# A change to a kernel

A Trainium2 kernel in raw Bass for eight cores. Each change is traced through the code before it is run; then its result is given, and at the end why.

## The inputs

From the reference program:

~~~python
kernel_name = 'mk_prb_d2_jaxref_r4_139f95'
~~~

The reference program's inputs, by name, type and shape, before any split over the cores:

~~~text
L0_attn_x: float32 [4, 1024, 256]
L0_attn_W_qkv: float32 [256, 768]
L0_attn_b_qkv: float32 [768]
L0_attn_W_out: float32 [256, 256]
L0_attn_b_out: float32 [256]
L0_ffn_Wq: float32 [256, 256]
L0_ffn_routers: float32 [255, 256]
L0_ffn_leaf_keys: float32 [256, 256]
L0_ffn_leaf_values: float32 [256, 256]
L0_ffn_Wout_w: float32 [256, 256]
L0_ffn_Wout_b: float32 [256]
L1_attn_W_kqv: float32 [256, 768]
L1_attn_b_kqv: float32 [768]
L1_attn_W_o: float32 [256, 256]
L1_attn_b_o: float32 [256]
L1_ffn_router_w: float32 [256, 8]
L1_ffn_gate_w: float32 [8, 256, 256]
L1_ffn_up_w: float32 [8, 256, 256]
L1_ffn_down_w: float32 [8, 256, 256]
L1_ffn_shared_gate_w: float32 [256, 512]
L1_ffn_shared_up_w: float32 [256, 512]
L1_ffn_shared_down_w: float32 [512, 256]
~~~

## The kernel

This version passes the check below. Parts that the changes do not touch are left out, as marked.

~~~python
from contextlib import ExitStack
import concourse.bass as bass
from concourse import mybir
F32 = mybir.dt.float32
BF16 = mybir.dt.bfloat16
F32R = mybir.dt.float32r
ACT = mybir.ActivationFunctionType
ALU = mybir.AluOpType
AX = mybir.AxisListType
P = 128
B, T, D = 4, 1024, 256
CORES = 8
PER_SEQ = CORES // B
TB = T // P
OWN = TB // PER_SEQ
C = OWN * P
KD = D // P
H, DK = 16, 16
NODE, DEPTH = 255, 8
E, ES = 8, 2
EA = E + ES
FF = 256
EPS = 1e-5
SCALE = 1.0 / DK ** 0.5
NEG = -1.0e30
LOWEST = -3.0e38
G4 = 4
NG = H // G4
RUNS = [(3, 0, 0), (2, 0, 1), (1, 0, 2)]
PART_AT = ((0, 1, 2), (2, 1, 0))
ROWS = sum(n for n, _, _ in RUNS) * DK
MAXR = 3
TG = 8
GT = P // TG
Q4 = 4
UT = P // Q4
CH = 2
NCH = TB // CH
CT_ = CH * P
ROWS_0 = ROWS + TG
MX = GT * MAXR
ROWS_1 = ROWS + MAXR + OWN
KQ_UNITS = [(0, 0), (2, 0), (0, 1), (1, 0), (3, 0), (1, 1)]
A_UNITS = [(hh, i, part) for hh in range(G4) for i in range(OWN) for part in range((2 * (i + 1) * P + C - 1) // C)]
NU = len(A_UNITS)
NQ = 2 * EA
SHARED = 2 * ES
D_LAG = 3
WW = 3
NHS, NHR = 3, 3
GU = 3
ACC, CTX_BANK = 3, 5
OUT_BANK = 6
BANKS_ALONE, BANKS_BESIDE, BANKS_LAST, BANKS_END = (4, 5, 6, 7, 0, 1, 2, 3), (5, 6, 7), (4, 6, 7), (4,)
class Steps:
    def __init__(self, eng, sem):
        self.eng, self.sem, self.n = eng, sem, 0
    def did(self, instruction):
        instruction.then_inc(self.sem, 1)
        self.n += 1
        self.eng.wait_ge(self.sem, self.n)
def spread(main, other):
    merged, k = [], 0
    for i, item in enumerate(main):
        merged += [item] * (item is not None)
        upto = len(other) * (i + 1) // len(main)
        merged += other[k:upto]
        k = upto
    return merged
def key_tile(j):
    return 2 * (j % OWN) + j // OWN
def a_width(i, part):
    return min(C, 2 * (i + 1) * P - part * C)
def slot(i):
    order = []
    def of(kind, j, quads=False):
        if 0 <= j < TB:
            order.extend([(kind, 0, Q4 * j + b) for b in range(Q4)] if quads else [(kind, 0, j)])
    chunk = i // CH + (2 if i % CH else 1)
    odd, even = ((i % CH == p) * (chunk < NCH) for p in (1, 0))
    tiles, sides = range(CH * chunk, CH * (chunk + 1)), (2 * chunk, 2 * chunk + 1)
    of("max0", i, True)
    of("norm1", i - 3)
    of("neg0", i)
    of("exp0", i - 1, True)
    order += [("norm0", 0, j) for j in tiles] * odd
    of("ctx0", i - 2)
    of("leafT0", i - 1)
    of("llow0", i - 1)
    order += [("qk0", 0, u) for u in sides] * even
    of("clow0", i - 2)
    if i + 1 >= TB - CH:
        of("stack0", i + 1)
    of("vg0", i + 1)
    of("turn1", i - 3)
    order += [("turn0", 0, j) for j in tiles] * odd
    of("pv0", i - 1)
    of("cload0", i - 1)
    order += [("split0", 0, u) for u in sides] * even + [("low0", 0, j) for j in tiles] * odd
    of("low1", i - 3)
    of("out0", i - 2)
    of("add0", i - 2)
    of("negT0", i)
    of("stats1", i - 2)
    of("tree0", i + 1)
    of("vload0", i + 1)
    if CH <= i + CH < TB - CH:
        of("stack0", i + CH)
    return order
def expert_order():
    order = []
    for q in range(NQ + D_LAG):
        for e, lag in (("G", 0), ("X", 1), ("U", 0), ("D", D_LAG), ("M", 0)):
            if 0 <= q - lag < NQ:
                order.append((e, 0, q - lag))
        if q in (0, 1):
            order.append((("route", "routeT")[q], 0, 0))
        n, odd = divmod(q - D_LAG - 1 + 2 * WW, 2)
        if not odd and WW <= n < EA:
            order += [("WH", 0, n), ("WL", 0, n)]
        elif odd and WW <= n + 1 and n + 2 < EA:
            order.append(("wload", 0, n + 2))
    return order + [("YE", 0, 0)]
def keys_order():
    order = [e for u in range(len(KQ_UNITS)) for e in [("KQ", 0, u)] + [("KS", 0, u - 1)] * (u > 0)]
    order += [("V", 0, 0), ("KS", 0, len(KQ_UNITS) - 1)]
    return order + [("V", 0, j) for j in range(1, TB)]
def find_max(g):
    order, of_head = [], NU // G4
    for u in range(NU):
        hh, k = divmod(u, of_head)
        order.append(("A", g, u))
        if k == 2 and hh > 0:
            order.append(("NT", g, hh - 1))
        if k == of_head - 1:
            order.append(("N", g, hh))
    return order + [("NT", g, G4 - 1)]
LEAD = 8
OUTPUT = [[("O1", 0, 0), ("O2", 0, 0)], [], [("O3", 0, 0)], [("O4", 0, n) for n in range(OWN)]]
LOAD = (45, 45, 36, 36, 25, 25, 15, 15)
def attention_order():
    steps = [(g, t) for g in range(NG) for t in range(TB)]
    maxima = [e for g in range(1, NG) for e in find_max(g)]
    per_group, at = len(maxima) // (NG - 1), LEAD
    order, end = [("S0", 0, 0), ("S1", 0, 0)] + [("YT", 0, j) for j in range(OWN)], []
    for k, (g, t) in enumerate(steps):
        upto = min(len(maxima), LEAD + per_group * g + per_group * sum(LOAD[:t + 1]) // sum(LOAD))
        found, at = maxima[at:upto], max(at, upto)
        cut = [len(found) * m // 4 for m in range(5)]
        main = [(e, *steps[k + 1]) for e in ("S0", "S1") if k + 1 < len(steps)] + [("PV", g, t)]
        to = order if g < NG - 1 else end
        for m in range(4):
            to += found[cut[m]:cut[m + 1]] + main[m:m + 1]
        if t == 1 and g > 0:
            to.append(("CT", g - 1, 0))
        if t == TB - 1:
            to.append(("CE", g, 0))
        if g == NG - 1 and 2 <= t < 2 + len(OUTPUT):
            to += OUTPUT[t - 2]
    end += [("CT", NG - 1, 0), ("O1", 0, 1), ("O2", 0, 1), ("O3", 0, 1)] + [("O4", 0, OWN + n) for n in range(OWN)]
    return order, end
def orders():
    first = range(CH)
    enter = lambda tiles: [(e, 0, j) for e in ("norm0", "turn0") for j in tiles]
    low = lambda tiles: [("low0", 0, j) for j in tiles]
    alone = enter(first) + [("weights0", 0, 0)] + low(first) + [("weights0", 0, 1)]
    alone += [("qk0", 0, 0), ("qk0", 0, 1), ("split0", 0, 0), ("split0", 0, 1), ("weights0", 0, 2)] + [("stack0", 0, j) for j in first]
    alone += [("vg0", 0, 0), ("tree0", 0, 0), ("vload0", 0, 0), ("stats0", 0, 1)] + enter(range(CH, 2 * CH)) + low(range(CH, 2 * CH))
    for i in range(OWN + 2):
        alone += slot(i) + ([("wload0", 0, 0)], [], [("wload", 0, 0)], [("wload", 0, 1)], [], [])[i]
        if i >= WW:
            n = i - WW
            alone += [("wload", 0, n + 1)] * (n > 0) + [("WH", 0, n), ("WL", 0, n)]
    alone.insert(alone.index(("exp0", 0, Q4)), ("weights0", 0, 3))
    rest = [e for i in range(OWN + 2, TB + 3) for event in slot(i)
            for e in [event] + [None] * (3 if i > TB and event[0] in ("ctx0", "clow0", "add0", "norm1", "turn1") else 0)]
    cut = rest.index(("low1", 0, OWN - 1)) + 7
    alone += rest[:cut] + [("logits", 0, 0)]
    beside = rest[cut:]
    experts, end = expert_order(), 5
    lead = find_max(1)[:LEAD]
    beside = spread(beside + keys_order() + find_max(0), experts[:-end]) + spread(lead, experts[-end:])
    return alone, beside, *attention_order()
ALONE, BESIDE, LAST, END = orders()
ORDER = ALONE + BESIDE + LAST + END
LAST_READ = {"turn0": "xlow_ready", "qk0": "qk_whole", "vg0": "tanh_done", "max0": "m0_maxed", "negT0": "nr0_ready",
             "exp0": "e0_ready", "pv0": "c0_evac", "leafT0": "llow_ready", "out0": "x2_done",
             "turn1": "blow_ready1", "logits": "lg_evac", "routeT": "cmbT_ready", "KQ": "kq_evac", "V": "v_evac",
             "A": "a_maxed", "NT": "nr_ready", "YT": "y_added", "CT": "cn_done", "O1": "wolow_ready"}
PER_GROUP = {"A": NU, "NT": G4, "CT": 1}
KEPT = {("G", 0, 0): [0], ("U", 0, 0): [1], ("G", 0, 1): [2], ("D", 0, 0): range(ACC, ACC + KD), ("PV", 0, 0): [CTX_BANK],
        ("O3", 0, 0): [OUT_BANK, OUT_BANK + 1]}
def share_banks():
    bank, before, last = {}, {}, {}
    for part, ring in ((ALONE, BANKS_ALONE), (BESIDE, BANKS_BESIDE), (LAST, BANKS_LAST), (END, BANKS_END)):
        turn = 0
        for event in part:
            if event[0] in LAST_READ:
                bank[event] = ring[turn % len(ring)]
                turn += 1
                before[event] = [last[bank[event]]] if bank[event] in last else []
                last[bank[event]] = event
            elif event in KEPT:
                before[event] = [last[n] for n in KEPT[event] if n in last]
    return bank, before
BANK, BANK_BEFORE = share_banks()
def build(nc, x, rows, w_qkv, b_qkv, w_out, b_out0, wq, routersT, leafT, woutT, wout_b, w_kqv, b_kqv, b_cols, w_o,
          b_o, router_w, w_gate, w_up, w_down, out):
    ctx = ExitStack()
    with ctx:
        def sb(name, shape, dt=F32):
            return ctx.enter_context(nc.sbuf_tensor(name, shape, dt))
# ... lines 213 to 241 left out
        LG = sb("LG", [P, OWN, E])
        LP = sb("LP", [P, OWN, E])
        CMB = sb("CMB", [P, OWN, E])
# ... lines 245 to 248 left out
        AREA = 40224
        base = nc.sbuf_base
        arena = sb("arena", [P, AREA])
        free, pieces = [0], []
        def take(shape, dt=F32, rows=P):
            words = 1
            for n in shape:
                words *= n
            if dt == BF16:
                words //= 2
            pieces.append(nc.alloc_sbuf_tensor_at(f"piece{len(pieces)}", [rows, *shape], dt, offset=base + 4 * free[0]))
            free[0] += (words + 7) // 8 * 8
            assert free[0] <= AREA, free[0]
            return pieces[-1][(slice(None),) * (1 + len(shape))]
        w0_r = take([2, KD, 3 * D], F32R)
        rq_r, wout_r, lw_r = (take([2, KD, D], F32R) for _ in range(3))
        KS0, QS0 = [take([CH, Q4, H, UT], BF16)], [take([CH, Q4, H, UT], BF16)]
        XF0 = [take([CH, Q4, KD, UT]) for _ in range(2)]
        parts0 = [take([CH, Q4, 3, KD, UT], BF16) for _ in range(2)]
        V0 = [take([GT, 32]) for _ in range(2)]
        nrT = [take([P], BF16) for _ in range(2)]
        Vt = [take([H, DK]) for _ in range(2)]
# ... lines 271 to 278 left out
        experts_at = free[0]
        free[0] = 0
        partsK = take([KD, 3, T], BF16)
        partsQ = take([KD, 3, C], BF16)
        KS = [take([G4, T], BF16) for _ in range(2)]
        QS = [take([G4, C], BF16) for _ in range(2)]
        vaug = take([TB, H, 32])
        XF = [take([C]) for _ in range(2)]
        assert free[0] <= experts_at
        free[0] = experts_at
# ... lines 289 to 295 left out
        HS = [take([C]) for _ in range(NHS)]
        HR = [take([2, C], F32R) for _ in range(NHR)]
        end_at = free[0]
        free[0] = staging_at
        wout_s, wo_s = (take([KD, D]) for _ in range(2))
        wq_s, rT_s, lT_s, wwT_s = (take([KD, D]) for _ in range(4))
        w0_s = take([KD, 3 * D])
        free[0] = end_at - KD * 3 * D
        w1_s = take([KD, 3 * D])
        free[0] = experts_at + (WW - 1) * 2 * KD * 3 * FF
        braw = take([5 * D], rows=1)
        blow = take([4 * D], F32R, rows=1)
        free[0] = hidden_at
        KS0.append(take([CH, Q4, H, UT], BF16))
        QS0.append(take([CH, Q4, H, UT], BF16))
        assert free[0] <= end_at - KD * 3 * D
        free[0] = experts_at
        KS += [take([G4, T], BF16) for _ in range(2)]
        QS += [take([G4, C], BF16) for _ in range(2)]
        PT = [take([G4, C]) for _ in range(2)]
        ctxN = take([OWN, D])
        CA = take([C])
        cT = [take([2, C], F32R) for _ in range(KD)]
        YT = take([KD, C])
        assert free[0] <= end_at
        PS = ctx.enter_context(nc.psum_tensor("PS", [P, 8, C], F32))
        scr_rows = nc.dram_tensor("scr_rows", rows.shape, BF16).ap()
        scr_qk0 = nc.dram_tensor("scr_qk0", (NCH, 2, CH, Q4, 3, DK, H // KD, KD, UT), BF16).ap()
        scr_v0 = nc.dram_tensor("scr_v0", (TB, H, TG, GT, DK), F32).ap()
        scr_c0 = nc.dram_tensor("scr_c0", (TB, Q4, 2 * KD, DK // KD, H, P // Q4), F32).ap()
        scr_k = nc.dram_tensor("scr_k", (KD, 3, DK, H // KD, T), BF16).ap()
        scr_q = nc.dram_tensor("scr_q", (KD, 3, DK, H // KD, C), BF16).ap()
        scr_cmb = nc.dram_tensor("scr_cmb", (E, C), F32).ap()
        scr_own = nc.dram_tensor("scr_own", (2, TG, UT), BF16).ap()
# ... lines 330 to 335 left out
        s = {name: ctx.enter_context(nc.semaphore(name)) for name in (
            "folds_loaded bcols_loaded x0_loaded x1_loaded others_loaded w0_loaded wv_loaded w_loaded rows_stored own_stored "
            "own_loaded rows_copied1 rows_copied2 const_done zeros_ready pick_ready fold_done high_done low_done "
            "rest_done brow_loaded bsum_ready blow_ready bias_ready consts_ready ones_ready raw0 raw1 ehigh_done elow_done "
            "d_step p_step "
            "var_ready rstd_ready xn_ready xT_done xhigh_ready xlow_ready qk_done qk_whole qk_evac split_ready "
            "partsq_stored partsk_stored stacked0 stacked1 stacked2 stacked3 stacked4 stacked5 stacked6 stacked7 proj_done v0_ready tanh_done gate_ready "
# ... lines 343 to 356 left out
        def bank_reads(event):
            return [(s[LAST_READ[kind]], g * PER_GROUP.get(kind, 0) + n + 1) for kind, g, n in BANK_BEFORE.get(event, ())]
        def buffer0(j):
            return 1 if j // CH == 1 else 0
        LAST_IN_PLACE = {j: max((b for b in range(j) if (buffer0(b), b % CH) == (buffer0(j), j % CH)), default=None) for j in range(TB)}
        STACK_DMAS = 2 * len(RUNS)
        def tokens(j, n=P):
            return slice(j % OWN * P, j % OWN * P + n)
        def quad_columns(stack_, rows_, u, c):
            j, b = divmod(u, Q4)
            return stack_[buffer0(j)][0:rows_, j % CH, c, :, :].rearrange("p h (t b) -> p b (h t)", b=Q4)[:, b, :]
        def key_columns(part, half_):
            return part.rearrange("p (s c t) -> p s c t", c=2, t=P)[:, :, half_, :]
# ... lines 370 to 377 left out
        def _(sp):
# ... lines 379 to 381 left out
            def load_expert(e):
                if e >= 2:
                    sp.wait_ge(s["elow_done"], e - 1)
                for o, w in enumerate((w_gate, w_up, w_down)):
                    sp.dma_start(raw[e % 2][:, :, o * FF:(o + 1) * FF], wv(w[e])).then_inc(raw_loaded[e % 2], 16)
            def load_runs(dst, keys, part, sem):
                at = 0
                for n, q_part, k_part in RUNS:
                    sp.dma_start(dst[at * DK:(at + n) * DK, :, :], part(k_part if keys else q_part, n)).then_inc(sem, 16)
                    at += n
            def copy_rows(j, sem):
                for stack_ in (QS0, KS0):
                    place, first = (stack_[b][ROWS:ROWS_0, k, :, :, :].rearrange("p c h t -> p (c h t)")
                                    for b, k in ((buffer0(j), j % CH), (0, 0)))
                    sp.dma_start(place, first).then_inc(sem, 16)
            sp.dma_start(xs[:, 0:CH, :], xv[:, 0:CH, :]).then_inc(s["x0_loaded"], 16)
            sp.dma_start(w0_s[:, :, 0:2 * D], wv(w_qkv)[:, :, 0:2 * D]).then_inc(s["w0_loaded"], 16)
# ... lines 399 to 401 left out
            for dst, src in ((wq_s, wq), (rT_s, routersT), (lT_s, leafT), (wwT_s, woutT)):
                sp.dma_start(dst, wv(src)).then_inc(s["folds_loaded"], 16)
            for o, src in ((BV0, row(b_qkv)[:, 2 * D:3 * D]), (BOUT, row(b_out0)), (4 * D, row(wout_b)),
                           (BV, row(b_kqv)[:, 2 * D:3 * D]), (BO, row(b_o))):
                sp.dma_start(braw[:, o:o + D], src).then_inc(s["brow_loaded"], 16)
            sp.wait_ge(s["own_stored"], 2 * 16)
            for stack_, src in ((QS0, rows_q0), (KS0, rows_k0)):
                to = stack_[0][ROWS:ROWS_0, 0, :, :, :].rearrange("p c h t -> p (c h) t")
                sp.dma_start(to, src.unsqueeze(1).to_broadcast([TG, Q4 * H, UT])).then_inc(s["own_loaded"], 16)
            sp.dma_start(xs[:, OWN:TB, :], xv[:, OWN:TB, :]).then_inc(s["others_loaded"], 16)
            for kind, g, n in ORDER:
                if kind == "split0":
                    ch, side = divmod(n, 2)
                    sp.wait_ge(s["split_ready"], n + 1)
                    sp.dma_start(scr_qk0[ch, side].rearrange("j c a d h b t -> (d h) (j c a) (b t)"),
                                 parts0[side].rearrange("p j c a b t -> p (j c a) (b t)")).then_inc(s[("partsq_stored", "partsk_stored")[side]], 16)
                elif kind == "stack0":
                    ch, j = divmod(n, CH)
                    buf = buffer0(n)
                    sp.wait_ge(s["partsq_stored"], 16 * (ch + 1))
                    sp.wait_ge(s["partsk_stored"], 16 * (ch + 1))
                    if ch == 1:
                        sp.wait_ge(s["low_done"], 2)
                    elif ch > 1:
                        sp.wait_ge(s["e0_scored"], Q4 * (LAST_IN_PLACE[n] + 1))
                    for dst, side in ((KS0[buf], 1), (QS0[buf], 0)):
# ... lines 428 to 430 left out
                        sp.wait_ge(s["own_loaded"], 2 * 16)
                        copy_rows(1, s["rows_copied1"])
                    elif n == 1:
                        sp.wait_ge(s["low_done"], 2)
                        for to in range(CH, 2 * CH):
                            copy_rows(to, s["rows_copied2"])
                elif kind == "vg0":
                    sp.wait_ge(s["v0_ready"], n + 1)
                    sp.dma_start(scr_v0[n].rearrange("g t c d -> (t c) g d"), Vt[n % 2]).then_inc(v0_stored[n % 2], 16)
                elif kind == "vload0":
                    sp.wait_ge(s["ones_ready"], 2)
                    sp.wait_ge(v0_stored[n % 2], 16 * (n // 2 + 1))
                    if n >= 2:
# ... lines 444 to 464 left out
                elif kind == "KS" and n in (3, 4) or kind == "YE":
                    for g_ in {3: (0,), 4: (1,), 0: (2, 3)}[n]:
                        sp.wait_ge(s["parts_stored"], 32 * (1 if g_ < 2 else 2))
                        if g_ == 0:
                            sp.wait_ge(s["rows_stored"], 16)
# ... lines 470 to 482 left out
        def _(pool):
            G = nc.gpsimd
            step = Steps(pool, s["p_step"])
            for side in range(2):
                own = flat_in[side * K0 + MAXR * P:(side + 1) * K0].rearrange("(r t g) -> r t g", t=TG, g=GT)
                G.dma_start(scr_own[side].rearrange("r (t b) -> r t b", b=Q4), own[:, :, 0:Q4]).then_inc(s["own_stored"], 16)
            G.dma_start(scr_rows, rows).then_inc(s["rows_stored"], 16)
            G.memset(one[:, :], 1.0)
            step.did(G.memset(half[:, :], -0.5))
            def power(at, n, count):
                pool.wait_ge(s["var_ready"], count)
                G.tensor_tensor(rstd[:, at:at + n], var[:, at:at + n], half[:, 0:n], ALU.pow).then_inc(s["rstd_ready"], 1)
            step.did(G.memset(ident[:, :], 0.0))
            step.did(G.affine_select(out=ident[:, :], in_=ident[:, :], compare_op=ALU.not_equal, fill=1.0,
                                     base=0, pattern=[[-1, P]], channel_multiplier=1))
            G.tensor_scalar(ones_r[:, :], ident[:, :], 0.0, 1.0, ALU.mult, ALU.add).then_inc(s["consts_ready"], 1)
            G.memset(bias_r[:, :].bitcast(F32), 0.0).then_inc(s["zeros_ready"], 1)
            power(0, CH, 1)
            pool.wait_ge(s["blow_ready"], 1)
            G.dma_start(bias_r[1:2, :], blow.bitcast(F32)).then_inc(s["bias_ready"], 16)
            for i in range(2):
                G.memset(V0[i][:, :, DK:32], 1.0).then_inc(s["ones_ready"], 1)
            power(CH, CH, 2)
            step.did(G.memset(mask_q[:, :], 0.0))
            step.did(G.memset(mask_k[:, :], 0.0))
            step.did(G.affine_select(out=mask_q[:, :], in_=mask_q[:, :], compare_op=ALU.is_ge, fill=NEG,
                                     base=0, pattern=[[-1, P]], channel_multiplier=1))
            step.did(G.affine_select(out=mask_k[:, :], in_=mask_k[:, :], compare_op=ALU.is_ge, fill=NEG,
                                     base=0, pattern=[[1, P]], channel_multiplier=-1))
            G.tensor_scalar(identb[:, :], ident[:, :], 1.0, None, ALU.mult).then_inc(s["const_done"], 1)
            pool.wait_ge(s["const_done"], 1)
            step.did(G.memset(pick[:, :], 1.0))
# ... lines 515 to 565 left out
        def _(dve):
            V = nc.vector
            step = Steps(dve, s["d_step"])
            def low(to, whole, high):
                return V.tensor_tensor(to, whole, high.bitcast(F32), ALU.subtract)
            def variances(tile0, at, n):
                for j in range(n):
                    i = V.bn_stats(st[:, at + j, :], xs[:, tile0 + j, :])
                step.did(i)
                for j in range(n):
                    i = V.bn_aggr(mv[:, at + j, :], st[:, at + j, :])
                step.did(i)
                V.tensor_scalar(var[:, at:at + n], mv[:, at:at + n, 1], EPS, None, ALU.add).then_inc(s["var_ready"], 1)
# ... lines 579 to 583 left out
            def normed(to, j, at):
                return V.tensor_scalar(to, xs[:, j, :], mv[:, at:at + 1, 0], rstd[:, at:at + 1], ALU.subtract, ALU.mult)
            def negated_parts(nm_, rest, to):
                step.did(V.tensor_scalar(to[0], nm_, -1.0, None, ALU.mult))
                step.did(V.scalar_tensor_tensor(rest, nm_, -1.0, to[0], ALU.mult, ALU.subtract))
                step.did(V.tensor_copy(to[1], rest))
                return V.tensor_tensor(to[2], rest, to[1], ALU.subtract)
# ... lines 591 to 607 left out
            for kind, g, n in ORDER:
# ... lines 609 to 617 left out
                elif kind == "low0":
                    dve.wait_ge(s["xhigh_ready"], n + 1)
                    low(xb[:, n // OWN, 1, :, tokens(n)], in_blocks(PS[:, BANK["turn0", 0, n], 0:D]),
                        xb[:, n // OWN, 0, :, tokens(n)]).then_inc(s["xlow_ready"], 1)
                elif kind == "split0":
                    side = n % 2
                    dve.wait_ge(s["qk_evac"], n + 1)
                    to = [parts0[side][:, :, :, PART_AT[side][p], :, :].rearrange("p j c k t -> p (j c) (k t)") for p in range(3)]
                    whole = XF0[side].rearrange("p j c k t -> p (j c) (k t)")
                    step.did(V.tensor_tensor(whole, whole, to[0], ALU.subtract))
                    step.did(V.tensor_copy(to[1], whole))
                    V.tensor_tensor(to[2], whole, to[1], ALU.subtract).then_inc(s["split_ready"], 1)
                elif kind == "weights0" and n == 0:
                    dve.wait_ge(s["high_done"], 1)
                    low(w0_r[:, 1, :, 0:2 * D], w0_s[:, :, 0:2 * D], w0_r[:, 0, :, 0:2 * D]).then_inc(s["low_done"], 1)
                    dve.wait_ge(s["x1_loaded"], 16)
                    variances(CH, CH, CH)
                elif kind == "weights0" and n == 1:
                    dve.wait_ge(s["brow_loaded"], 5 * 16)
                    V.tensor_tensor(braw[:, BOUT:BOUT + D], braw[:, BOUT:BOUT + D], braw[:, 4 * D:5 * D], ALU.add).then_inc(s["bsum_ready"], 1)
                    dve.wait_ge(s["high_done"], 2)
                    low(w0_r[:, 1, :, 2 * D:3 * D], w0_s[:, :, 2 * D:3 * D], w0_r[:, 0, :, 2 * D:3 * D])
                    dve.wait_ge(s["high_done"], 3)
                    low(blow, braw[:, 0:4 * D], bias_r[0:1, :]).then_inc(s["blow_ready"], 1)
                elif kind == "weights0" and n == 2:
                    dve.wait_ge(s["high_done"], 4)
                    low(rq_r[:, 1, :, :], PS[:, 0:2, 0:D], rq_r[:, 0, :, :])
                    low(lw_r[:, 1, :, :], PS[:, 2:4, 0:D], lw_r[:, 0, :, :]).then_inc(s["low_done"], 1)
                elif kind == "weights0":
                    for m, (r, w) in enumerate(((wout_r, wout_s), (w1_r[:, :, :, :], w1_s), (wo_r[:, :, :, :], wo_s),
                                                (rw_r[:, :, :, :], rw_s[:, :, :]))):
                        dve.wait_ge(s["high_done"], m + 5)
                        last = low(r[:, 1, :, :], w, r[:, 0, :, :])
                    last.then_inc(s["rest_done"], 1)
                elif kind == "max0":
                    j, b = divmod(n, Q4)
                    dve.wait_ge(s["m0_scored"], n + 1)
                    V.tensor_reduce(nm0[:, :].rearrange("p (c b) -> p c b", b=Q4)[:, :, b], in_quads(PS[:, BANK[event], :]),
                                    AX.X, ALU.max).then_inc(s["m0_maxed"], 1)
                elif kind == "neg0":
                    dve.wait_ge(s["m0_maxed"], Q4 * (n + 1))
                    if n >= 1:
                        dve.wait_ge(s["n0T_done"], n)
# ... lines 661 to 675 left out
                elif kind == "add0":
                    dve.wait_ge(s["out_done"], n + 1)
                    V.tensor_tensor(xs[:, n, :], PS[:, BANK["out0", 0, n], 0:D], xs[:, n, :], ALU.add).then_inc(s["x2_done"], 1)
                elif kind == "stats1":
                    dve.wait_ge(s["x2_done"], n + 1)
# ... lines 681 to 736 left out
                elif kind == "O2":
                    dve.wait_ge(s["wohigh_ready"], n + 1)
                    low(cT[n][:, 1, :], PS[:, BANK["O1", 0, n], :], cT[n][:, 0, :]).then_inc(s["wolow_ready"], 1)
                elif kind == "O4":
                    j = n % OWN
# ... lines 742 to 749 left out
        def _(act):
            A = nc.scalar
            def spread_weights(r):
                src = scr_cmb[r:r + 1, :].partition_broadcast(P).rearrange("p o t -> p (o t)")
                act.dma_start(cb[r % 2], src).then_inc(cb_loaded[r % 2], 16)
            act.wait_ge(s["w0_loaded"], 16)
            A.copy(w0_r[:, 0, :, 0:2 * D], w0_s[:, :, 0:2 * D]).then_inc(s["high_done"], 1)
            for kind, g, n in ORDER:
                event = (kind, g, n)
                if kind == "turn0":
                    act.wait_ge(s["xT_done"], n + 1)
                    A.copy(xb[:, n // OWN, 0, :, tokens(n)], in_blocks(PS[:, BANK[event], 0:D])).then_inc(s["xhigh_ready"], 1)
                elif kind == "qk0":
                    ch, side = divmod(n, 2)
                    act.wait_ge(s["qk_done"], n + 1)
                    if ch >= 1:
                        act.wait_ge(s[("partsq_stored", "partsk_stored")[side]], 16 * ch)
                    got = PS[:, BANK[event], :].rearrange("p (b j t) -> p b j t", b=KD, j=CH)
                    if n == 0:
                        act.wait_ge(s["bcols_loaded"], 16)
                    for b in range(KD):
                        for j in range(CH):
                            last = A.activation(XF0[side][:, j, :, b, :].rearrange("p c (t b) -> p c t b", b=Q4), token_order(got[:, b, j, :]),
                                                ACT.Identity, bias=bcols[:, KD * side + b:KD * side + b + 1])
                    last.then_inc(s["qk_whole"], 1)
                    act.wait_ge(s["qk_whole"], n + 1)
                    A.copy(parts0[side][:, :, :, PART_AT[side][0], :, :].rearrange("p j c k t -> p (j c) (k t)"),
                           XF0[side].rearrange("p j c k t -> p (j c) (k t)")).then_inc(s["qk_evac"], 1)
                elif kind == "weights0" and n == 1:
                    act.wait_ge(s["wv_loaded"], 16)
                    A.copy(w0_r[:, 0, :, 2 * D:3 * D], w0_s[:, :, 2 * D:3 * D]).then_inc(s["high_done"], 1)
                    act.wait_ge(s["bsum_ready"], 1)
                    act.wait_ge(s["zeros_ready"], 1)
                    A.copy(bias_r[0:1, :], braw[:, 0:4 * D]).then_inc(s["high_done"], 1)
                elif kind == "weights0" and n == 2:
                    act.wait_ge(s["fold_done"], 1)
                    A.copy(rq_r[:, 0, :, :], PS[:, 0:2, 0:D])
                    A.copy(lw_r[:, 0, :, :], PS[:, 2:4, 0:D]).then_inc(s["high_done"], 1)
                elif kind == "weights0" and n == 3:
                    act.wait_ge(s["w_loaded"], 4 * 16)
                    for r, w in ((wout_r, wout_s), (w1_r[:, :, :, :], w1_s), (wo_r[:, :, :, :], wo_s),
                                 (rw_r[:, :, :, :], rw_s[:, :, :])):
                        A.copy(r[:, 0, :, :], w).then_inc(s["high_done"], 1)
                elif kind == "vg0":
                    act.wait_ge(s["proj_done"], n + 1)
                    if n >= 2:
                        act.wait_ge(v0_stored[n % 2], 16 * (n // 2))
                    if n >= 1:
                        act.wait_ge(s["leaf_ready"], n)
                    A.copy(Vt[n % 2], PS[:, BANK[event], 0:D].rearrange("p (h d) -> p h d", d=DK)).then_inc(s["v0_ready"], 1)
                    A.activation(gates[:, 0:NODE], PS[:, BANK[event], D:D + NODE], ACT.Tanh, scale=0.5).then_inc(s["tanh_done"], 1)
                    act.wait_ge(s["tanh_done"], n + 1)
                    A.activation(gates[:, 0:NODE], gates[:, 0:NODE], ACT.Copy, scale=0.5, bias=0.5).then_inc(s["gate_ready"], 1)
                elif kind == "negT0":
                    act.wait_ge(s["n0T_done"], n + 1)
                    if n >= 2:
                        act.wait_ge(s["e0_scored"], Q4 * (n - 1))
                    A.copy(nrT[n % 2], PS[:, BANK[event], 0:P]).then_inc(s["nr0_ready"], 1)
                elif kind == "exp0":
                    j, b = divmod(n, Q4)
# ... lines 810 to 828 left out
                elif kind == "leafT0":
                    act.wait_ge(s["lT_done"], n + 1)
                    if n >= 2:
                        act.wait_ge(s["out_done"], n - 1)
                    A.copy(clT[n % 2][:, 0, KD:2 * KD, :], in_blocks(PS[:, BANK[event], 0:D])).then_inc(s["lhigh_ready"], 1)
                elif kind == "WH":
                    act.wait_ge(raw_loaded[n % 2], 48 * (n // 2 + 1))
                    if n == WW - 1:
                        act.wait_ge(s["bias_ready"], 16)
                    elif n >= WW:
                        act.wait_ge(s["y_done"], 2 * (n - WW) + 2)
                    A.copy(ww[n % WW][:, 0, :, :], raw[n % 2]).then_inc(s["ehigh_done"], 1)
                elif kind == "turn1":
                    act.wait_ge(s["lnT_done"], n + 1)
                    A.copy(xb[:, n // OWN, 0, :, tokens(n)], in_blocks(PS[:, BANK[event], 0:D])).then_inc(s["bhigh_ready"], 1)
                elif kind == "logits":
                    act.wait_ge(s["lg_done"], 1)
                    A.copy(LG[:, :, :], PS[:, BANK[event], 0:OWN * E].rearrange("p (j e) -> p j e", e=E)).then_inc(s["lg_evac"], 1)
                elif kind == "route":
                    act.wait_ge(s["lshifted"], 1)
# ... lines 849 to 861 left out
                elif kind == "X":
                    act.wait_ge(s["hf_ready"], n + 1)
                    if n >= NHR:
                        act.wait_ge(s["y_done"], n - NHR + 1)
                    A.copy(HR[n % NHR][:, 0, :], HS[n % NHS]).then_inc(s["hhigh_ready"], 1)
                    r = n // 2 - ES
                    if n % 2 == 1 and 0 <= r and r + 2 < E:
# ... lines 869 to 891 left out
                elif kind == "NT":
                    act.wait_ge(s["nsT_done"], g * G4 + n + 1)
                    A.copy(QS[g][ROWS:ROWS + MAXR, n, :], PS[ROWS:ROWS + MAXR, BANK[event], :]).then_inc(s["nr_ready"], 1)
                elif kind in ("S0", "S1"):
                    p, w = int(kind[1]), C - n // 2 * P
# ... lines 897 to 901 left out
                elif kind == "CE":
                    act.wait_ge(s["pv_done"], (g + 1) * TB)
                    if g > 0:
                        act.wait_ge(s["ctxT_done"], g)
                    A.copy(CA, PS[:, CTX_BANK, :]).then_inc(s["c_evac"], 1)
                elif kind == "O1":
                    act.wait_ge(s["woT_done"], n + 1)
                    A.copy(cT[n][:, 0, :], PS[:, BANK[event], :]).then_inc(s["wohigh_ready"], 1)
        @block.tensor
        def _(pe):
            M = nc.tensor
            def three(to, left, right, start, stop=True, blocks=range(KD)):
                passes = [(k, a, z) for k in blocks for a, z in ((0, 0), (0, 1), (1, 0))]
                for n, (k, a, z) in enumerate(passes):
                    last = M.matmul(to, left(a, k), right(z, k), start=start and n == 0, stop=stop and n + 1 == len(passes))
                return last
            def bias(to, at, n):
                M.matmul(to, ones_r[:, 0:P], bias_r[:, at:at + n], start=True, stop=False)
            pe.wait_ge(s["consts_ready"], 1)
            for kind, g, n in ORDER:
                event = (kind, g, n)
                for sem, count in bank_reads(event):
                    pe.wait_ge(sem, count)
                if kind == "weights0" and n == 2:
                    pe.wait_ge(s["folds_loaded"], 64)
                    for bank, left, right in ((0, wq_s, rT_s), (2, lT_s, wwT_s)):
                        for m in range(KD):
                            for k in range(KD):
                                last = M.matmul(PS[:, bank + m, 0:D], left[:, k, m * P:(m + 1) * P], right[:, k, :], start=k == 0, stop=k == KD - 1)
# ... lines 931 to 936 left out
                elif kind == "qk0":
                    ch, side = divmod(n, 2)
                    pe.wait_ge(s["xlow_ready"], CH * (ch + 1))
                    if n == 0:
                        pe.wait_ge(s["low_done"], 1)
                    t = tokens(CH * ch, CT_)
                    for b in range(KD):
                        to, o = PS[:, BANK[event], b * CT_:(b + 1) * CT_], side * D + b * P
                        last = three(to, lambda a, k: w0_r[:, a, k, o:o + P], lambda z, k: xb[:, CH * ch // OWN, z, k, t], True)
                    last.then_inc(s["qk_done"], 1)
                elif kind == "vg0":
                    if n == 0:
                        pe.wait_ge(s["low_done"], 2)
                        pe.wait_ge(s["bias_ready"], 16)
                    pe.wait_ge(s["xlow_ready"], n + 1)
                    tile = xb[:, n // OWN, :, :, tokens(n)]
                    bias(PS[:, BANK[event], 0:D], BV0, D)
                    three(PS[:, BANK[event], 0:D], lambda a, k: tile[:, a, k, :], lambda z, k: w0_r[:, z, k, 2 * D:3 * D], False)
                    three(PS[:, BANK[event], D:2 * D], lambda a, k: tile[:, a, k, :], lambda z, k: rq_r[:, z, k, :],
                          True).then_inc(s["proj_done"], 1)
                elif kind == "max0":
                    if n % Q4 == 0:
# ... lines 959 to 970 left out
                elif kind == "negT0":
# ... lines 972 to 974 left out
                    M.matmul(PS[:, BANK[event], 0:P], ns0[:, :], identb[:, :],
                             start=True, stop=True).then_inc(s["n0T_done"], 1)
                elif kind == "exp0":
                    j, b = divmod(n, Q4)
                    if b == 0:
                        pe.wait_ge(s["nr0_ready"], j + 1)
                    if n == 0:
                        pe.wait_ge(s["pick_ready"], 1)
# ... lines 983 to 1125 left out
def kernel(**inputs):
# ... lines 1127 to 1150 left out
    eights, tiles, pairs = np.arange(P) // GT, np.arange(T) // P, np.arange(C) // P
# ... lines 1152 to 1156 left out
    for core in range(CORES):
# ... lines 1158 to 1166 left out
    aps = [nc.dram_tensor(f"in_{k}", v.shape, mybir.dt.from_np(v.dtype), kind="ExternalInput").ap() for k, v in laid[0].items()]
    out = nc.dram_tensor("out_0", (C, D), F32, kind="ExternalOutput").ap()
# ... lines 1169 to 1171 left out
    for core in range(CORES):
# ... lines 1173 to 1176 left out
~~~

## The check

Each version is built for the chip and then run in the instruction-level simulator with its race detector on. The run must end, and the outputs must be finite and agree with the reference within bounds. A version can fail by a data race, a semaphore race, a deadlock, NaN or inf, wrong values, a read of memory that it has not written, or a refusal by the build. The simulator fills memory that was never written with NaN and refuses most reads of bytes that still belong to an earlier tile.

## Change 1, to the kernel above

~~~diff
--- before.py
+++ after.py
@@ -76,36 +76,36 @@
     def of(kind, j, quads=False):
         if 0 <= j < TB:
             order.extend([(kind, 0, Q4 * j + b) for b in range(Q4)] if quads else [(kind, 0, j)])
-    chunk = i // CH + (2 if i % CH else 1)
-    odd, even = ((i % CH == p) * (chunk < NCH) for p in (1, 0))
-    tiles, sides = range(CH * chunk, CH * (chunk + 1)), (2 * chunk, 2 * chunk + 1)
+    even = i % CH == 0
+    enter = [n for n in range(i + 2 * CH, i + 3 * CH) if even and n < TB]
+    side = [CH * ((i + 3) // CH) + even] * (0 < i and (i + 3) // CH < NCH)
+    if i + 1 >= 2 * CH or i == 0:
+        for n in (CH, CH + 1) if i == 0 else (i + 1,):
+            of("stack0", n)
     of("max0", i, True)
-    of("norm1", i - 3)
     of("neg0", i)
-    of("exp0", i - 1, True)
-    order += [("norm0", 0, j) for j in tiles] * odd
-    of("ctx0", i - 2)
-    of("leafT0", i - 1)
-    of("llow0", i - 1)
-    order += [("qk0", 0, u) for u in sides] * even
-    of("clow0", i - 2)
-    if i + 1 >= TB - CH:
-        of("stack0", i + 1)
+    of("leafT0", i)
+    order += [("qk0", 0, u) for u in side]
+    of("norm1", i - 2)
+    of("negT0", i)
+    of("llow0", i)
+    of("ctx0", i - 1)
     of("vg0", i + 1)
-    of("turn1", i - 3)
-    order += [("turn0", 0, j) for j in tiles] * odd
-    of("pv0", i - 1)
-    of("cload0", i - 1)
-    order += [("split0", 0, u) for u in sides] * even + [("low0", 0, j) for j in tiles] * odd
-    of("low1", i - 3)
-    of("out0", i - 2)
-    of("add0", i - 2)
-    of("negT0", i)
-    of("stats1", i - 2)
     of("tree0", i + 1)
+    of("turn1", i - 2)
+    of("exp0", i, True)
+    of("clow0", i - 1)
     of("vload0", i + 1)
-    if CH <= i + CH < TB - CH:
-        of("stack0", i + CH)
+    order += [("split0", 0, u) for u in side]
+    of("low1", i - 2)
+    of("out0", i - 1)
+    order += [("norm0", 0, n) for n in enter]
+    of("pv0", i)
+    of("cload0", i)
+    order += [("turn0", 0, n) for n in enter]
+    of("add0", i - 1)
+    of("stats1", i - 1)
+    order += [("low0", 0, n) for n in enter]
     return order
 def expert_order():
     order = []
@@ -163,18 +163,19 @@
     first = range(CH)
     enter = lambda tiles: [(e, 0, j) for e in ("norm0", "turn0") for j in tiles]
     low = lambda tiles: [("low0", 0, j) for j in tiles]
-    alone = enter(first) + [("weights0", 0, 0)] + low(first) + [("weights0", 0, 1)]
-    alone += [("qk0", 0, 0), ("qk0", 0, 1), ("split0", 0, 0), ("split0", 0, 1), ("weights0", 0, 2)] + [("stack0", 0, j) for j in first]
-    alone += [("vg0", 0, 0), ("tree0", 0, 0), ("vload0", 0, 0), ("stats0", 0, 1)] + enter(range(CH, 2 * CH)) + low(range(CH, 2 * CH))
-    for i in range(OWN + 2):
-        alone += slot(i) + ([("wload0", 0, 0)], [], [("wload", 0, 0)], [("wload", 0, 1)], [], [])[i]
-        if i >= WW:
-            n = i - WW
+    second = range(CH, 2 * CH)
+    alone = enter(first) + [("weights0", 0, 0)] + low(first) + [("qk0", 0, 0), ("qk0", 0, 1), ("split0", 0, 0), ("split0", 0, 1)]
+    alone += enter(second) + low(second) + [("weights0", 0, 1), ("qk0", 0, 2), ("qk0", 0, 3)] + [("stack0", 0, j) for j in first]
+    alone += [("split0", 0, 2), ("split0", 0, 3), ("weights0", 0, 2), ("vg0", 0, 0), ("tree0", 0, 0), ("vload0", 0, 0), ("stats0", 0, 1)]
+    for i in range(OWN + 1):
+        alone += slot(i) + ([("wload0", 0, 0)], [("wload", 0, 0)], [("wload", 0, 1)], [], [])[i]
+        if i >= WW - 1:
+            n = i - WW + 1
             alone += [("wload", 0, n + 1)] * (n > 0) + [("WH", 0, n), ("WL", 0, n)]
-    alone.insert(alone.index(("exp0", 0, Q4)), ("weights0", 0, 3))
-    rest = [e for i in range(OWN + 2, TB + 3) for event in slot(i)
-            for e in [event] + [None] * (3 if i > TB and event[0] in ("ctx0", "clow0", "add0", "norm1", "turn1") else 0)]
-    cut = rest.index(("low1", 0, OWN - 1)) + 7
+    alone.insert(alone.index(("clow0", 0, 0)), ("weights0", 0, 3))
+    rest = [e for i in range(OWN + 1, TB + 2) for event in slot(i)
+            for e in [event] + [None] * (3 if i >= TB and event[0] in ("ctx0", "clow0", "add0", "norm1", "turn1") else 0)]
+    cut = rest.index(("low1", 0, OWN - 1)) + 1
     alone += rest[:cut] + [("logits", 0, 0)]
     beside = rest[cut:]
     experts, end = expert_order(), 5
@@ -264,7 +265,7 @@
         rq_r, wout_r, lw_r = (take([2, KD, D], F32R) for _ in range(3))
         KS0, QS0 = [take([CH, Q4, H, UT], BF16)], [take([CH, Q4, H, UT], BF16)]
         XF0 = [take([CH, Q4, KD, UT]) for _ in range(2)]
-        parts0 = [take([CH, Q4, 3, KD, UT], BF16) for _ in range(2)]
+        parts0 = [[take([CH, Q4, 3, KD, UT], BF16) for _ in range(2)]]
         V0 = [take([GT, 32]) for _ in range(2)]
         nrT = [take([P], BF16) for _ in range(2)]
         Vt = [take([H, DK]) for _ in range(2)]
@@ -305,6 +306,8 @@
         free[0] = experts_at + (WW - 1) * 2 * KD * 3 * FF
         braw = take([5 * D], rows=1)
         blow = take([4 * D], F32R, rows=1)
+        free[0] = experts_at
+        parts0.append([take([CH, Q4, 3, KD, UT], BF16) for _ in range(2)])
         free[0] = hidden_at
         KS0.append(take([CH, Q4, H, UT], BF16))
         QS0.append(take([CH, Q4, H, UT], BF16))
@@ -414,7 +417,7 @@
                     ch, side = divmod(n, 2)
                     sp.wait_ge(s["split_ready"], n + 1)
                     sp.dma_start(scr_qk0[ch, side].rearrange("j c a d h b t -> (d h) (j c a) (b t)"),
-                                 parts0[side].rearrange("p j c a b t -> p (j c a) (b t)")).then_inc(s[("partsq_stored", "partsk_stored")[side]], 16)
+                                 parts0[ch == 1][side].rearrange("p j c a b t -> p (j c a) (b t)")).then_inc(s[("partsq_stored", "partsk_stored")[side]], 16)
                 elif kind == "stack0":
                     ch, j = divmod(n, CH)
                     buf = buffer0(n)
@@ -498,11 +501,11 @@
             G.tensor_scalar(ones_r[:, :], ident[:, :], 0.0, 1.0, ALU.mult, ALU.add).then_inc(s["consts_ready"], 1)
             G.memset(bias_r[:, :].bitcast(F32), 0.0).then_inc(s["zeros_ready"], 1)
             power(0, CH, 1)
+            power(CH, CH, 2)
             pool.wait_ge(s["blow_ready"], 1)
             G.dma_start(bias_r[1:2, :], blow.bitcast(F32)).then_inc(s["bias_ready"], 16)
             for i in range(2):
                 G.memset(V0[i][:, :, DK:32], 1.0).then_inc(s["ones_ready"], 1)
-            power(CH, CH, 2)
             step.did(G.memset(mask_q[:, :], 0.0))
             step.did(G.memset(mask_k[:, :], 0.0))
             step.did(G.affine_select(out=mask_q[:, :], in_=mask_q[:, :], compare_op=ALU.is_ge, fill=NEG,
@@ -620,9 +623,9 @@
                     low(xb[:, n // OWN, 1, :, tokens(n)], in_blocks(PS[:, BANK["turn0", 0, n], 0:D]),
                         xb[:, n // OWN, 0, :, tokens(n)]).then_inc(s["xlow_ready"], 1)
                 elif kind == "split0":
-                    side = n % 2
+                    ch, side = divmod(n, 2)
                     dve.wait_ge(s["qk_evac"], n + 1)
-                    to = [parts0[side][:, :, :, PART_AT[side][p], :, :].rearrange("p j c k t -> p (j c) (k t)") for p in range(3)]
+                    to = [parts0[ch == 1][side][:, :, :, PART_AT[side][p], :, :].rearrange("p j c k t -> p (j c) (k t)") for p in range(3)]
                     whole = XF0[side].rearrange("p j c k t -> p (j c) (k t)")
                     step.did(V.tensor_tensor(whole, whole, to[0], ALU.subtract))
                     step.did(V.tensor_copy(to[1], whole))
@@ -762,8 +765,10 @@
                 elif kind == "qk0":
                     ch, side = divmod(n, 2)
                     act.wait_ge(s["qk_done"], n + 1)
-                    if ch >= 1:
+                    if ch >= 2:
                         act.wait_ge(s[("partsq_stored", "partsk_stored")[side]], 16 * ch)
+                    elif ch == 1:
+                        act.wait_ge(s["split_ready"], n - 1)
                     got = PS[:, BANK[event], :].rearrange("p (b j t) -> p b j t", b=KD, j=CH)
                     if n == 0:
                         act.wait_ge(s["bcols_loaded"], 16)
@@ -773,7 +778,7 @@
                                                 ACT.Identity, bias=bcols[:, KD * side + b:KD * side + b + 1])
                     last.then_inc(s["qk_whole"], 1)
                     act.wait_ge(s["qk_whole"], n + 1)
-                    A.copy(parts0[side][:, :, :, PART_AT[side][0], :, :].rearrange("p j c k t -> p (j c) (k t)"),
+                    A.copy(parts0[ch == 1][side][:, :, :, PART_AT[side][0], :, :].rearrange("p j c k t -> p (j c) (k t)"),
                            XF0[side].rearrange("p j c k t -> p (j c) (k t)")).then_inc(s["qk_evac"], 1)
                 elif kind == "weights0" and n == 1:
                     act.wait_ge(s["wv_loaded"], 16)
@@ -833,6 +838,9 @@
                     A.copy(clT[n % 2][:, 0, KD:2 * KD, :], in_blocks(PS[:, BANK[event], 0:D])).then_inc(s["lhigh_ready"], 1)
                 elif kind == "WH":
                     act.wait_ge(raw_loaded[n % 2], 48 * (n // 2 + 1))
+                    if n == 0:
+                        act.wait_ge(s["partsq_stored"], 2 * 16)
+                        act.wait_ge(s["partsk_stored"], 2 * 16)
                     if n == WW - 1:
                         act.wait_ge(s["bias_ready"], 16)
                     elif n >= WW:
~~~

### Trace

1. The hunks, in order.
- `slot(i)`: new event order. Lags shrink by one for `exp0`, `leafT0`, `ctx0`, `pv0`, `out0` and `norm1`; `qk0`/`split0` come one side per slot; `stack0` opens the slot; `norm0`/`turn0`/`low0` move.
- `orders()`: the prologue now runs tiles 2, 3 and `qk0` 2, 3 before `weights0` 2. The slot ranges, the `weights0` 3 place and `cut` change too. Through `share_banks` this renumbers the PSUM banks.
- `parts0` becomes a list of pairs; the second pair lies at `experts_at`.
- SP `split0` store, DVE `split0` and ACT copy index `parts0[ch == 1][side]`.
- Pool: `power(CH, CH, 2)` moves ahead of the wait on `blow_ready`.
- ACT `qk0`: chunk 1 waits on `split_ready` in place of `partsq_stored`/`partsk_stored`.
- ACT `WH` 0: two added waits for 32.

2. Slots by hand, with TB=8, CH=2, NCH=4. `enter` gives 4, 5 in slot 0 and 6, 7 in slot 2. `side` gives `qk0` 4, 5, 6, 7 in slots 1, 2, 3, 4; at i=5, (5+3)//2=4 is not below 4. `stack0` gives 2, 3 in slot 0, then 4 to 7 in slots 3 to 6. `qk0` 4 needs `xlow_ready` 6, and tiles 4, 5 end in slot 0. `qk0` 6 in slot 3 needs 8, given in slot 2. `stack0` 4 in slot 3 needs both stores of chunk 2, issued in slots 1 and 2. `stack0` 6 in slot 5 needs chunk 3, issued in slots 3 and 4. Every event index appears once and in rising order.

3. Reuse of the stacks. `LAST_IN_PLACE` is 0 for tile 4, 1 for 5, 4 for 6 and 5 for 7, so the waits on `e0_scored` are 4, 8, 20 and 24. `exp0` j now sits in slot j, so tile 6 in slot 5 waits for work of slot 4, and tile 7 in slot 6 for slot 5. Each lies earlier in the order.

4. Can two stores in flight meet one wait on `partsq_stored`? The Trainium skill's DMA page warns of exactly that when DMAs share a semaphore. SP issues `split0` 0, 1, then `stack0` 0 waits for 16 on both semaphores, and only then come `split0` 2, 3. `stack0` 2 waits for 32 before `split0` 4. ACT's `qk0` 4 and 5 wait for 32 on the query and key sides before chunk 2 is stored, so the wait in `WH` 0 (after slot 2) asks for what ACT has seen already. `split0` 6 follows `stack0` 4, whose wait is 48. No count is filled by a later store.

5. `XF0` and `parts0` at chunk 1. ACT `qk0` 2 rewrites `XF0[0]` after `split_ready` ≥ 1, which DVE raises on its last read of that buffer; `qk0` 3 asks for 2. The parts go to the second pair, so the unfinished store of chunk 0 is untouched. For chunk 2 the first pair is guarded by 32. Size: 2·4·3·2·32 = 1536 bf16 = 768 words, two of them 1536 words. `braw` sits at `experts_at` + 6144 words, beyond them. The expert buffer there is guarded by the waits in `WH` 0. What else is staged at that place is in lines left out.

6. Does the prologue deadlock? SP's `stack0` 1 now waits for `low_done` 2 before issuing `split0` 2. DVE reaches `weights0` 2 after `split0` 2, 3, which need `qk_evac` 4; ACT's `qk0` 2, 3 need `split_ready` 1, 2 and PE. None needs an SP instruction behind that wait. `var_ready` 2 comes from `weights0` 0 on DVE, before `norm0` 2, and Pool's moved `power` serves it without waiting for `blow_ready`, which DVE only raises in `weights0` 1. No cycle shows.

7. PSUM banks. `BANKS_ALONE` is 4, 5, 6, 7, 0, 1, 2, 3. The events in `LAST_READ` before `weights0` 2, in the new order: `turn0` 0→4, `turn0` 1→5, `qk0` 0→6, `qk0` 1→7, `turn0` 2→0, `turn0` 3→1, `qk0` 2→2, `qk0` 3→3. Then `vg0` 0→4. The folds of `weights0` 2 do not draw from the ring: they write `PS[:, bank + m, 0:D]` for bank 0 and 2 and m 0, 1, that is banks 0 to 3. In the old order only banks 4 to 7 were in use at that point.

8. Is PE held off banks 0 to 3 before the folds? `bank_reads` goes by `BANK_BEFORE`, and `share_banks` fills that only for kinds in `LAST_READ` or events in `KEPT`. `weights0` is in neither, so its list is empty. The branch itself opens with `pe.wait_ge(s["folds_loaded"], 64)`, a count of SP loads, and then issues the matmuls.
- Banks 0 and 1: their last reader is `low0`, raising `xlow_ready`. PE's `qk0` 2 waited for `xlow_ready` ≥ CH·2 = 4, so these are free.
- Banks 2 and 3: ACT reads them with `A.activation(XF0[side]..., token_order(got[...]), ...)` after `qk_done` 3 and 4, and raises `qk_whole` 3 and 4. PE waits on `qk_whole` only through `bank_reads` of a later event given those banks. Between `qk0` 3 and the folds lie `stack0` and `split0`, which give PE no work in the printed code.

9. Could another path order ACT's reads before the folds? `folds_loaded` rises from four SP loads issued at the start. PE's waits before are `xlow_ready` 4 and `low_done` 1, neither after ACT's `qk0` 2 or 3 evacuation. In the other direction, ACT waits on `fold_done` only in its own `weights0` 2, after those reads. So PE's write of bank 2, then 3, is concurrent with ACT's four activations from each. ACT starts on bank 3 only once `qk0` 3 is complete, when PE already has just the folds ahead. The Trainium skill's PSUM page says that a TensorE write and a ScalarE read in one bank and quadrant at once raise a collision. All 128 partitions are touched on both sides, and columns 0 to 255 are the same bytes.

10. Remaining places. `weights0` 3 goes before `clow0` 0 in slot 1, ahead of `out0` 0. `low1` 3 is in slot 5, the first of `rest`, so `cut` finds it, and `logits` follows four finished tiles. `vg0` 0 waits for `low_done` 2, too late for step 9. The router and some DVE branches are left out.

11. Weighing. Scheduling, semaphores and buffers of the stores hold. The renumbered ring puts `qk0` 2 and 3 in banks 2 and 3, which the folds overwrite with no wait on `qk_whole`. That absence is there on every schedule. Spoiled query and key values could follow, but the unordered access is met first. The forecast is a data race on PSUM banks 2 and 3.

Verdict before the run: it fails with a data race (chance of passing: 4 in 100).

### Result

The version failed with a data race.

~~~text
PsumBankConflict: PSUM bank conflict (core 0): PE WRITE(PS) and the earlier Activation READ(PS) both use PSUM bank 2, partitions 0-31, and nothing orders them: the earlier instruction is Activation instruction #21 and engine PE is only synchronized with Activation instructions through #15.
Prior Instruction I-1930 : ACT Activation out=[dt.float32@piece6_55_set+288:[[512, 128], [64, 4], [1, 32]]] in=[dt.float32@PS_set+1408:[[4096, 128], [4, 4], [16, 8], [1, 4]], dt.float32@bcols_set+1:[[8, 128], [1, 1]], 1, 0] func=ActivationFunctionType.Identity  update:S[qk_whole]++1
Current Instruction I-2749 :  PE Matmult out=[dt.float32@PS_set+1024:[[4096, 128], [1, 256]]] in=[dt.float32@piece66_115_set:[[512, 128], [1, 256]], dt.float32@piece65_114_set:[[512, 128], [1, 128]]] start_tensor_calc=True stop_tensor_calc=False tile_size=(128, 128) tile_position=(0, 0) 
~~~

## Trying a fix

Steps 8 and 9 found this. PE's write at `PS_set+1024` is the first fold in bank 2; Activation's read at 1408 is `qk0` 2's last block, 384 columns further. PE needs `qk_whole` 4, covering bank 3 too.

~~~diff
--- before.py
+++ after.py
@@ -933,4 +933,5 @@
                 if kind == "weights0" and n == 2:
                     pe.wait_ge(s["folds_loaded"], 64)
+                    pe.wait_ge(s["qk_whole"], 2 * CH)
                     for bank, left, right in ((0, wq_s, rT_s), (2, lT_s, wwT_s)):
                         for m in range(KD):
~~~

`qk_whole` reaches 4 only after ACT's last activation on bank 3, so both banks are read before the folds. ACT's `qk0` 2 and 3 need PE products already issued and `split_ready` 1 and 2, none of which waits for `fold_done`, so no cycle arises. `vg0` 0 still waits for `low_done` 2 before the folded banks are reused. The remaining risk is a fault in the reordered slots or in left-out branches that the first race hid. Chance of passing: 84 in 100.

The patched version deadlocked.

~~~text
DeadlockException: Deadlock detected!
simulate(): machine quiescent with 41 timeline(s) still parked — deadlock:
  core 0 I-1321: parked on SemWait { wait: SyncWait { sync_type: semaphore, id: 128, ant_name: Some("ehigh_done"), wait_mode: sem_ge_imm, wait_value: Some(5), wait_reg: None }, receive_overhead_ns: 11 }
  core 0 I-2301: parked on SemWait { wait: SyncWait { sync_type: semaphore, id: 166, ant_name: Some("e0_scored"), wait_mode: sem_ge_imm, wait_value: Some(31), wait_reg: None }, receive_overhead_ns: 8 }
  core 0 I-2303: parked on DeviceAcquire { device: Engine { engine: Activation, component: WAIT_STAGE }, role: OTHER, parts: DeviceParts { mask: 65535, mode: 0 } }
  core 0 I-345: parked on SemWait { wait: SyncWait { sync_type: semaphore, id: 171, ant_name: Some("c0_stored1"), wait_mode: sem_ge_imm, wait_value: Some(64), wait_reg: None }, receive_overhead_ns: 0 }
[cut]
~~~

### A second try, on top of the first

The PSUM conflict is gone; a deadlock it hid now shows, and the list is cut. Recounted through `spread`, the order is `turn1` 5, `exp0` 28, 29, 30, `WH` 4, `exp0` 31, `WL` 4, `low1` 5. On the three banks of `BANKS_BESIDE`, `exp0` 30 inherits the bank of `turn1` 5, so PE waits for `blow_ready1` 6 from DVE's `low1` 5. DVE stands before that at `WL` 4, likely the wait for `ehigh_done` 5. ACT's `WH` 4 would raise it but lies behind ACT's wait for `e0_scored` 31. SP's likely wait, `c0_stored1` 64, only follows. The change put `turn1` before four `exp0` events and `low1` after them. No bank may come round before its reader. Putting `turn1` after `exp0`, as before the change, does that and keeps `cut` where it is.

~~~diff
--- before.py
+++ after.py
@@ -93,6 +93,6 @@
     of("vg0", i + 1)
     of("tree0", i + 1)
+    of("exp0", i, True)
     of("turn1", i - 2)
-    of("exp0", i, True)
     of("clow0", i - 1)
     of("vload0", i + 1)
~~~

No ring event of the slot now lies between `turn1` and `low1`, so `exp0` 30 inherits the bank of `exp0` 27. The other delayed readers, `llow0` and `add0`, also come before their bank's next turn. `turn1` stays behind `norm1` and ahead of `norm0`, and `cut` still selects the same events. Banks are renumbered, but their waits are derived anew. A fault later in the experts or in left-out branches may remain. Chance of passing: 83 in 100.

The patched version passed the check.

The first patch's wait cleared the bank conflict; the second, taking back the change's place for `turn1`, ended the deadlock. Together they cure both faults (not run on a chip). Given up: folds of banks 0 and 1 beside ACT's last reads, and `turn1` ahead of `exp0`. "`exp0` 30 inherits the bank of `exp0` 27" is false: it takes that of `negT0` 7. "No bank may come round before its reader" is too strict, as the next section shows. The printed part of the deadlock message names no engine for its semaphore waits and shows no wait of PE on `blow_ready1`, and the branches of DVE, ACT and SP that would hold these waits are left out. That circle is therefore inferred from the order and the counts; the pass after moving `turn1` agrees with it. `share_banks` still ignores the folds.

## Why change 1 failed

Two rules decide. An instruction that names fixed banks, outside `share_banks`, must be ordered after the last reader of each, by its own wait or by one its engine has already passed, as `xlow_ready` 4 did for banks 0 and 1. Before the change the ring had used only banks 4 to 7 when the folds ran, and `vg0` waited for `low_done` 2 afterwards.

The second: engines work through one `ORDER`, each in its own order, so an event may not wait for a reader that stands later unless that reader's engine can get there without it. A reader placed before its bank's next turn is the simple way to keep this, not the only one: in the second run `exp0` 26 took the bank of `turn1` 4 ahead of `low1` 4, and the run got past it, since no `WH` and `WL` pair stood between them. Before the change `low1` followed `turn1` with no `exp0` event between them. The count of waits was never short there; only the order closed a circle, once `spread` put `WH` 4 and `WL` 4 into it.

The PSUM page adds that a TensorE write meeting a ScalarE read in one bank and quadrant raises an error and mostly spoils the read, so a run of the first version on a chip could end with that error and wrong values (not run).

The trace in hindsight. The forecast of a data race was right. Steps 7 to 9 decided it. Step 9's list of PE waits is short: `consts_ready` 1 and `xlow_ready` 2 come earlier too, and the `turn0` branch is left out; the message's #15 settles that none reaches `qk0` 2. The message names bank 2; the same holds for bank 3 by the code, though no run named it. Step 11 was wrong that the scheduling holds: the second run deadlocked. Steps 2 and 7 checked the slots' indices and the ring up to the folds, but not the three-bank ring of `BANKS_BESIDE` with the experts spread into it. Step 5 on the expert staging and step 10 on the router rested on left-out lines. The patched version leaves the second `parts0` pair and its waits as they are; its pass supports steps 3 to 6 in the simulator only.

To carry over. When a reordering puts more events through a rotating bank ring, recount the ring up to every instruction that names fixed banks, and check that its engine is ordered after the last reader of each. Then check, in the merged order, that each reader comes before its bank's next turn, or that its engine can reach it without the event that waits for it.
